# A change to a kernel

A Trainium2 kernel in raw Bass. Each change is traced through the code before it is run; then its result is given, and at the end why.

## The inputs

From the reference program:

~~~python
kernel_name = 'mk_adaln_ffn_d2_seqx_r8_1b144c'
~~~

The reference program's inputs, by name, type and shape:

~~~text
x: float32 [16, 128, 128]
cond_64: float32 [16, 64]
fside_16xSxS_0: float32 [16, 128, 128]
mask_BxS_bf1: bool [16, 128]
mask_BxS_bk0: bool [16, 128]
L0_cond_g_norm: float32 [128]
L0_cond_Wq: float32 [128, 1024]
L0_cond_Wkv: float32 [128, 128]
L0_cond_q_scale: float32 [64]
L0_cond_k_scale: float32 [64]
L0_cond_null_attn_bias: float32 [16]
L0_cond_w0: float32 [1, 128]
L0_cond_b0: float32 [128]
L0_cond_g0: float32 [128]
L0_cond_w1: float32 [128, 128]
L0_cond_b1: float32 [128]
L0_cond_g1: float32 [128]
L0_cond_w2: float32 [128, 16]
L0_cond_b2: float32 [16]
L0_cond_Wout: float32 [1024, 128]
L0_cond_g_out: float32 [128]
L0_ffn_ln1_g: float32 [128]
L0_ffn_ln1_b: float32 [128]
L0_ffn_w1: float32 [512, 128]
L0_ffn_b1: float32 [512]
L0_ffn_ln2_g: float32 [512]
L0_ffn_ln2_b: float32 [512]
L0_ffn_w2: float32 [128, 512]
L0_ffn_b2: float32 [128]
L1_cond_g_in: float32 [128]
L1_cond_null_attn_bias: float32 [16]
L1_cond_Wq: float32 [128, 1024]
L1_cond_Wkv: float32 [128, 128]
L1_cond_Wo: float32 [1024, 128]
L1_cond_g_out: float32 [128]
L1_ffn_gate_w: float32 [8, 128]
L1_ffn_gate_b: float32 [8]
L1_ffn_W1: float32 [8, 128, 512]
L1_ffn_b1: float32 [8, 512]
L1_ffn_W2: float32 [8, 512, 128]
L1_ffn_b2: float32 [8, 128]
~~~

## The kernel

This version passes the check below. Parts that the changes do not touch are left out, as marked.

~~~python
from contextlib import ExitStack
import concourse.bass as bass
from concourse import mybir
F32 = mybir.dt.float32
BF16 = mybir.dt.bfloat16
U32 = mybir.dt.uint32
I32 = mybir.dt.int32
U8 = mybir.dt.uint8
ALU = mybir.AluOpType
ACT = mybir.ActivationFunctionType
X_AXIS = mybir.AxisListType.X
P = 128
NB = 16
HEADS = 16
DH = 64
HIDDEN = 512
FB = HIDDEN // P
EXPERTS = 8
CAP = 320
# ... lines 20 to 31 left out
QB = 32
QUADS = NB // 4
UNITS = P // QB
KEYS = P + 2
# ... lines 36 to 45 stand in the diff
LN_EPS = 1e-5
def build(nc, a, out):
    ctx = ExitStack()
    with ctx:
        def sb(name, shape, dt=F32):
            return ctx.enter_context(nc.sbuf_tensor(name, shape, dt))
        def pb(name, shape, dt=F32):
            return ctx.enter_context(nc.psum_tensor(name, shape, dt))
        def sem(name):
            return ctx.enter_context(nc.semaphore(name))
        def dram(name, shape, dt=F32):
# ... lines 57 to 63 stand in the diff
        Y = sb("Y", [P, NB, ROW])
        ident = sb("ident", [P, P])
        ones = sb("ones", [P, P])
        ones_bf = sb("ones_bf", [P, P], BF16)
        before_bf = sb("before_bf", [P, P], BF16)
        rows = sb("rows", [P, P])
        cols = sb("cols", [P, P])
        Wq = [sb("Wq0", [P, HEADS * DH]), sb("Wq1", [P, HEADS * DH])]
        Wkv = [sb("Wkv0", [P, P]), sb("Wkv1", [P, P])]
        Wkk = sb("Wkk", [P, 2, DH])
        Wo = [sb("Wo0", [P, 8, P]), sb("Wo1", [P, 8, P + EXPERTS])]
        bias = [sb("bias0", [P, BIAS_AT[-1]]), sb("bias1", [P, BIAS_AT[-1]])]
        nullb = [sb("nullb0", [P, 4]), sb("nullb1", [P, 4])]
        mask_u8 = [sb("mask0_u8", [P, NB * P], U8), sb("mask1_u8", [P, NB * P], U8)]
        mask = [sb("mask0", [P, NB, KEYS], BF16), sb("mask1", [P, NB, KEYS], BF16)]
        g_out = [sb("g_out0", [P, P]), sb("g_out1", [P, P])]
        kqs = sb("kqs", [P, DH])
        qs_row = sb("qs_row", [P, DH])
        nk_row = sb("nk_row", [P, DH])
        vnull = sb("vnull", [P, DH])
        nk0 = sb("nk0", [P, 1])
        w1_raw = sb("w1_raw", [P, FB, P])
        w2_raw = sb("w2_raw", [P, FB, P])
        w1T = sb("w1T", [P, HIDDEN])
# ... lines 88 to 92 left out
        tern = sb("tern", [P, 2, HIDDEN])
        wabs = sb("wabs", [P, 2])
        wmean = sb("wmean", [P, 2])
        wscale = sb("wscale", [P, 2])
        fb2 = sb("fb2", [P, P])
        rel_rows = sb("rel_rows", [P, 5, P])
        rel_w1 = sb("rel_w1", [P, P])
        rel_w2 = sb("rel_w2", [P, HEADS])
        rel_b2 = sb("rel_b2", [HEADS, 1])
        rel_h = sb("rel_h", [P, P])
        rel_n = sb("rel_n", [P, P])
        rel_s = sb("rel_s", [P, P])
        rel_T = sb("rel_T", [P, P])
        rel_tab = sb("rel_tab", [HEADS, 2 * P])
# ... lines 107 to 109 left out
        small = sb("small", [P, 16])
        gate_rows = sb("gate_rows", [EXPERTS, P])
        gated = sb("gated", [P, EXPERTS])
        gate_sum = sb("gate_sum", [P, EXPERTS])
        gate_b = sb("gate_b", [P, EXPERTS])
        mb2 = sb("mb2", [P, EXPERTS, P])
        stats = sb("stats", [P, NB, 6])
        mv = sb("mv", [P, NB, 2])
        ve = sb("ve", [P, NB])
        rstd = sb("rstd", [P, NB])
        o_st = sb("o_st", [P, 2, 6])
        o_mv = sb("o_mv", [P, 2, 2])
# ... lines 122 to 198 left out
        psT = pb("psT", [P, 2, 512])
        psQ = pb("psQ", [P, 2, 512])
        psO = pb("psO", [P, 512])
        psA = pb("psA", [P, 512])
# ... lines 203 to 205 left out
        psH = [[psQ[:, 0, :], psQ[:, 1, :]], [psO[:], psA[:]]]
        C_GN0, C_GIN1, C_LN1G, C_LN1B, C_LN2G, C_LN2B, C_MB1 = 0, 1, 2, 3, 4, 8, 12
        C_VN, C_NK, C_QS, C_KS, C_GO1, C_FB1 = 44, 45, 46, 47, 48, 49
        N_ROWS = 53
        rows_in = sem("rows_in")
        x_in = sem("x_in")
# ... lines 212 to 217 stand in the diff
        rel_out = sem("rel_out")
        rel_in = sem("rel_in")
        scratch_out = sem("scratch_out")
        const_done = sem("const_done")
        pool_step = sem("pool_step")
        dve_step = sem("dve_step")
# ... lines 224 to 228 left out
        s = {n: sem(n) for n in names}
        for n in ["cols_psum", "wabs_ready", "rel_s_ready", "rel_n_ready", "rel_psum", "rel_T_ready",
                  "tern_ready", "ternT_psum", "masks_ready", "setup_read", "ffnw_ready", "cols_ready"]:
            s[n] = sem(n)
# ... lines 233 to 246 left out
        def unit_bias(layer, u):
            return bias[layer][:, BIAS_AT[u]:BIAS_AT[u + 1]].rearrange(
                "p (h e k) -> p h e k", h=2, e=2)
# ... lines 250 to 256 left out
        def over(eng, count, body, first=2, last=2):
            for t in range(first):
                body(t, t % 2)
            with eng.Fori(first // 2, (count - last) // 2) as k:
                body(2 * k, 0)
                body(2 * k + 1, 1)
            for t in range(count - last, count):
                body(t, t % 2)
# ... lines 265 to 275 left out
        def no(t, value):
            return isinstance(t, int) and t == value
        @block.sync
        def _(sp):
            n_rows = 0
            def row(name, r0, n=1, k=P, at_col=0):
                nonlocal n_rows
                src = a[name]
                src = at(src, src.offset, [[k, n], [1, k]])
                sp.dma_start(rows[r0:r0 + n, at_col:at_col + k], src).then_inc(rows_in, 16)
                n_rows += 1
            def spread(dst, name, k, done, offset=0):
                src = a[name]
# ... lines 289 to 299 stand in the diff
            row("L0_ffn_ln1_b", C_LN1B)
            row("L0_ffn_ln2_g", C_LN2G, 4)
            row("L0_ffn_ln2_b", C_LN2B, 4)
# ... lines 303 to 355 stand in the diff
                                     at(fs, ((8 * hh + 2 * m) * P + QB * u) * P,
                                        [[P, QB], [P * P, 2], [1, WIDTH[u] - 1]])).then_inc(table_in, 16)
            def clear_slots(c):
                sp.dma_start(at(slot_d[c], 0, [[ROW, P], [P * ROW, SLOTS // P], [1, ROW]]),
                             empty[:].unsqueeze(1).broadcast_to([P, SLOTS // P, ROW])).then_inc(scratch_out, 16)
            def clear_back(c):
                for r in range(0, NB, 4):
                    sp.dma_start(at(back_d[c], r * P * P, [[P, P], [P * P, 4], [1, P]]),
                                 zero_row[:]).then_inc(scratch_out, 16)
            def load_expert(e, i):
                sp.dma_start(eW1[i][:], a["L1_ffn_W1"][e]).then_inc(s[f"e_w{i}"], 16)
                sp.dma_start(eW2[i][:], a["L1_ffn_W2"][e].rearrange("(j p) d -> p j d", p=P)).then_inc(
                    s[f"e_w{i}"], 16)
            def load_slots(e, i):
                for t0, t1, p0, p1, c, r0 in PIECES:
                    src = slot_d[c][bass.ds(e * CAP + r0, (t1 - t0) * (p1 - p0)), :].rearrange(
                        "(t p) r -> p t r", p=p1 - p0)
                    sp.dma_start(xb[i][p0:p1, t0:t1, :], src).then_inc(s[f"e_x{i}"], 16)
            def spread_values(layer):
                def batch(b, i):
                    B = b + NB * layer
                    sp.wait_ge(s["v_ready"], B + 1)
                    for g in range(4):
                        sp.dma_start(vp_u0[i][QB * g:QB * (g + 1), g // 2, DH * (g % 2):DH * (g % 2 + 1)],
                                     vp[i][0:QB, :]).then_inc(s[f"vp_in{i}"], 16)
# ... lines 381 to 393 stand in the diff
            for c in range(TOPK):
                sp.wait_ge(s[f"slots_out{c}"], 16 * NB)
            load_slots(0, 0)
            load_slots(1, 1)
            with sp.Fori(0, EXPERTS // 2 - 1) as k:
                for i in range(2):
# ... lines 400 to 404 left out
                    load_expert(e + 2, i)
            for c in range(TOPK):
                sp.wait_ge(s[f"e_sent{c}"], 16 * 3 * EXPERTS)
            for q in range(4):
                for c in range(TOPK):
                    src = at(back_d[c], 4 * q * P * P, [[P, P], [P * P, 4], [1, P]])
                    sp.dma_start(back[:, c, 4 * q:4 * q + 4, :], src).then_inc(s[f"back_in{q}"], 16)
            out_v = out.rearrange("b n d -> n b d")
            for q in range(4):
                sp.wait_ge(s["z_step"], 2 * (q + 1))
                sp.dma_start(out_v[:, 4 * q:4 * q + 4, :], X[:, 4 * q:4 * q + 4, :]).then_inc(
# ... lines 416 to 418 left out
        def _(pool):
            pool.memset(ident[:], 0.0).then_inc(const_done, 1)
            pool.memset(ones[:], 1.0).then_inc(const_done, 1)
            pool.memset(ones_bf[:], 1.0).then_inc(const_done, 1)
            pool.memset(half[:], -0.5).then_inc(const_done, 1)
# ... lines 424 to 431 stand in the diff
                pool.memset(vp_u0[i][:], 0.0).then_inc(const_done, 1)
                pool.memset(vp_u1[i][:], 0.0).then_inc(const_done, 1)
            pool.memset(w2g[:, :, P:P + 1], 1.0 / HIDDEN).then_inc(const_done, 1)
            pool.wait_ge(const_done, 16)
            pool.affine_select(ident[:], ident[:], pattern=[[-1, P]], compare_op=ALU.not_equal, fill=1.0,
                               base=0, channel_multiplier=1).then_inc(const_done, 1)
            pool.affine_select(before_bf[:], ones_bf[:], pattern=[[1, P]], compare_op=ALU.is_gt, fill=0.0,
                               base=0, channel_multiplier=-1).then_inc(const_done, 1)
            pool.iota(pos_i[:], pattern=[[0, 1]], base=P - 1, channel_multiplier=-1).then_inc(const_done, 1)
            pool.iota(io_i[:], pattern=[[1, EXPERTS]], base=0, channel_multiplier=0).then_inc(const_done, 1)
            pool.iota(trash_i[:], pattern=[[0, 1]], base=SLOTS, channel_multiplier=1).then_inc(const_done, 1)
            pool.iota(tok_i[:], pattern=[[P, NB]], base=0, channel_multiplier=1).then_inc(const_done, 1)
            pool.iota(ept[:], pattern=[[0, 1]], base=TOKENS, channel_multiplier=1).then_inc(const_done, 1)
            pool.wait_ge(const_done, CONSTS)
            pool.tensor_copy(empty[:, ID_AT:ID_AT + 1].bitcast(I32), ept[:]).then_inc(scratch_out, 1)
            pool.tensor_copy(Y[:, :, ID_AT:ID_AT + 1].bitcast(I32), tok_i[:].unsqueeze(2)).then_inc(scratch_out, 1)
# ... lines 448 to 460 stand in the diff
                    v = unit_bias(1, u)[QB * m:QB * (m + 1)].rearrange("p h e k -> p (h e) k")[:, :, 1:WIDTH[u]]
                    pool.affine_select(v, v, pattern=[[0, 4], [-1, WIDTH[u] - 1]], compare_op=ALU.is_ge,
                                       fill=FAR, base=QB * u, channel_multiplier=1).then_inc(pool_step, 1)
                pool.wait_ge(pool_step, k + 1)
            def q_rsqrt(b, h):
                lo, hi = ((0, 9), (9, HEADS + 1))[h]
                apart(pool, (s["q_floor"], 2 * b + h + 1))
                rsqrt(qrn[:, lo:hi], qssc[:, lo:hi], hi - lo, s["rn_ready"])
            def values_set(layer, b, i):
# ... lines 470 to 472 left out
                pool.tensor_tensor(vp[i][:], kvs[:, DH:P], vnull[:], ALU.subtract).then_inc(s["v_ready"], 1)
# ... lines 474 to 496 left out
            def attention_first():
                def batch(b, i):
                    first, last = no(b, 0), no(b, NB - 1)
                    if not first:
                        q_rsqrt(b, 1)
                        values_set(0, b, i)
                    if not last:
                        mask_bias(0, b + 1, 0, 1 - i)
                        mask_bias(0, b + 1, 1, 1 - i)
# ... lines 506 to 521 stand in the diff
                def batch(b, i):
                    if not no(b, NB - 1):
                        for u in range(UNITS):
                            mask_bias(1, b + 1, u, 1 - i)
                        values_set(1, b + 1, 1 - i)
                    if not (no(b, 0) or no(b, 1)):
                        output_rstd(b - 2, i)
                    if isinstance(b, int) and b >= NB - 3:
                        for t in range(3 * (b - NB + 3), 3 * (b - NB + 4)):
                            scatter(t, 0)
                    if no(b, 1):
# ... lines 533 to 545 left out
            def f_squares(g):
                for h in range(2):
                    pool.wait_ge(s["f_sq"], 4 * g + 2 * h + 2)
                    pool.tensor_tensor(sq[2 * h], sq[2 * h], sq[2 * h + 1], ALU.add).then_inc(s["f_add"], 1)
                pool.wait_ge(s["f_add"], 2 * g + 2)
                held(pool, s["f_o_psum"], 4 * (g - 1))
                pool.tensor_tensor(ssum[:, g % 2, :], sq[0], sq[2], ALU.add).then_inc(s["f_ss"], 1)
            def f_scale(g):
                pool.wait_ge(s["f_var"], g + 1)
                rsqrt(zrstd[:], zve[:], 4, s["f_rstd"])
            def f_input_rstd(g):
                pool.wait_ge(s["x_var"], g + 1)
                rsqrt(rstd[:, 4 * g:4 * g + 4], ve[:, 4 * g:4 * g + 4], 4, s["x_rstd"])
            dense_rstd(QUADS - 1)
            for g in range(QUADS):
                f_squares(g)
# ... lines 562 to 567 stand in the diff
            f_scale(QUADS - 1)
            attention_second()
            for t in range(*GROUPS[2]):
                scatter(t, 2)
            def send(e, i):
                for n, (t, p0, p1, c) in enumerate(SENDS):
                    sent = 16 * 3 * e + 16 * (n // 2)
                    apart(pool, (s["e_y"], TILES * e + t + 1), (s[f"e_sent{c}"], sent))
                    pool.indirect_dma_start(back_d[c], bass.IndirectOffsetOnAxis(
                        tags[i][0:p1 - p0, t if p0 == 0 else TILES, 0:1].bitcast(U32), 0), yb[i][p0:p1, t, :],
                                            None).then_inc(s[f"e_sent{c}"], 16)
            over(pool, EXPERTS, send)
# ... lines 580 to 607 stand in the diff
                held(pe, s["y_done"], B - 3)
                held(pe, s["v_read"], B)
# ... lines 610 to 614 left out
                pe.transpose(psA[:, 0:P], xn[:, i, :], ident[:]).then_inc(s["xnT_psum"], 1)
            def project_values(b, i):
                pe.wait_ge(s["xnT_ready"], b + 1)
                held(pe, s["kk_ready"], b)
                pe.matmul(psA[:, P:2 * P], xnT[i][:], Wkv[0][:], start=True, stop=True).then_inc(s["kv_psum"], 1)
# ... lines 620 to 721 left out
            def attention_first():
                def batch(b, i):
                    first, last = no(b, 0), no(b, NB - 1)
                    turn_queries(b, 1)
# ... lines 726 to 731 stand in the diff
                    if not first:
                        values_pair(b - 1, 1 - i)
                    if not last:
                        project_heads(b + 1, 1, 1 - i)
# ... lines 736 to 741 stand in the diff
                    if not first:
                        values(b - 1, 1 - i)
                    scores(0, b, 3, i)
                    if not last and not no(b, NB - 2):
                        turn_input(0, b + 2, i)
                    if not last:
# ... lines 748 to 763 stand in the diff
                gate_rows_T()
                turn_probs(NB - 1, 3, 1)
                values(NB - 1, 1)
                project(0, NB - 1, 1, False)
            def attention_second():
                def batch(b, i):
                    B = b + NB
                    first, last = no(b, 0), no(b, NB - 1)
                    for u in range(UNITS):
                        scores(1, b, u, i)
                        if u < 2 and not first:
# ... lines 775 to 887 left out
            def expert(e, i):
# ... lines 889 to 899 left out
                for c in range(2):
                    held(pe, s["e_y_add"], 2 * e - 1 + c)
                    for n, t in enumerate(SIDES[c]):
# ... lines 903 to 907 left out
            over(pe, EXPERTS, expert)
        @block.scalar
        def _(act):
# ... lines 911 to 923 stand in the diff
                for j in range(FB):
                    m = act.activation(w2g[:, j, 0:P], w2T[:, j, :], ACT.Copy,
                                       scale=cols[:, C_LN2G + j:C_LN2G + j + 1])
                m.then_inc(s["f_w2g"], 1)
            def gate_WoT():
                act.wait_ge(s["ss_step"], 2 * NB)
                for h in range(2):
                    act.wait_ge(s["g_T_psum"], h + 2)
                    act.copy(WoT[:, 4 * h:4 * h + 4, :].rearrange("p j d -> p (j d)"), psQ[:, h, :]).then_inc(
# ... lines 933 to 970 left out
            def weights(n, u):
                for g in range(4):
                    act.wait_ge(s["scores_ready"], 4 * n + g + 1)
                    v = sc[u][:, g // 2, g % 2, :]
                    m = act.activation(v, v, ACT.Exp, bias=negmax[:, u, g:g + 1], scale=-1.0,
                                       accum_out=psum_row[:, u, g:g + 1])
# ... lines 977 to 987 left out
            def attention_first():
                def batch(b, i):
                    first, last = no(b, 0), no(b, NB - 1)
# ... lines 991 to 995 left out
                    if not first:
# ... lines 997 to 1001 left out
                    if not first:
                        weights_T(b - 1, 3, 1 - i)
                    weights(4 * b + 1, 1)
                    weights(4 * b + 2, 2)
                    if not last and not no(b, NB - 2):
# ... lines 1007 to 1019 stand in the diff
                weights_T(NB - 1, 2, 1)
                down_scaled()
                gate_WoT()
                weights_T(NB - 1, 3, 1)
            def attention_second():
                def batch(b, i):
                    B = b + NB
                    n = 4 * B
                    first, last = no(b, 0), no(b, NB - 1)
                    for u in range(UNITS):
# ... lines 1030 to 1094 left out
            def expert(e, i):
# ... lines 1096 to 1100 left out
                if not no(e, EXPERTS - 1):
# ... lines 1102 to 1104 left out
            over(act, EXPERTS, expert)
            scaled(EXPERTS - 1, 1, 1)
        @block.vector
        def _(dve):
            steps = 0
            def step(ins):
                nonlocal steps
# ... lines 1112 to 1193 stand in the diff
                mean, r = normed(b)
                dve.tensor_scalar(xn[:, i, :], X[:, b, :], mean, r, ALU.subtract, ALU.mult).then_inc(
                    s["xn_ready"], 1)
            def values_in(layer, b, i):
# ... lines 1198 to 1204 left out
                if layer == 0:
                    dve.tensor_copy(kvs[:], psA[:, P:2 * P]).then_inc(s["v_read"], 1)
                else:
                    v0 = V_AT[1]
                    dve.tensor_copy(kvs[:, DH:P], psA[:, v0:v0 + DH]).then_inc(s["v_read"], 1)
# ... lines 1210 to 1216 left out
            def sum_squares(b, h):
                lo, hi = (0, 9) if h == 0 else (9, HEADS + 1)
                dve.wait_ge(s["sq_ready"], 2 * b + h + 1)
                dve.tensor_reduce(qss[:, lo:hi], qsq[:, lo:hi, :], X_AXIS, ALU.add).then_inc(s["ss_step"], 1)
            def floored(b, h):
                lo, hi = (0, 9) if h == 0 else (9, HEADS + 1)
                apart(dve, (s["ss_step"], 2 * b + h + 1))
                dve.tensor_scalar(qssc[:, lo:hi], qss[:, lo:hi], 1e-24, None, ALU.max).then_inc(s["q_floor"], 1)
# ... lines 1225 to 1231 left out
            def biased(n, u, i):
                apart(dve, (s["probs_ready"], n - 3), (s["bias_ready"], n + 1), (s["scores_psum"], n + 1))
                for g in range(4):
                    h, e = g // 2, g % 2
                    dve.tensor_tensor_reduce(sc[u][:, h, e, :], unit_psum(u)[:, h, e, :], unit_masked(i, u)[:, h, e, :],
                                             -1.0, -FAR, ALU.add, ALU.min,
                                             accum_out=negmax[:, u, g:g + 1]).then_inc(s["scores_ready"], 1)
# ... lines 1239 to 1286 left out
            def rescale(b, i):
                dve.wait_ge(s["n_step"], 2 * b + 1)
                dve.tensor_scalar(Y[:, b, 0:P + EXPERTS], centred[:], o_rs[:, i:i + 1], None, ALU.mult).then_inc(
                    s["n_step"], 1)
            def dense_stats(g):
                quad = slice(4 * g, 4 * g + 4)
                dve.wait_ge(s["y_done"], 4 * g + 4)
                for t in range(4 * g, 4 * g + 4):
                    ins = dve.bn_stats(stats[:, t, :], Y[:, t, 0:P])
                step(ins)
                for t in range(4 * g, 4 * g + 4):
                    ins = dve.bn_aggr(mv[:, t, :], stats[:, t, :])
                step(ins)
                dve.wait_ge(s["o_small"], 4 * g + 4)
                dve.tensor_tensor(hve[:, quad], hvs[:, quad], mv[:, quad, 1], ALU.add).then_inc(s["h_var"], 1)
            def attention_first():
                def batch(b, i):
                    n = 4 * b
# ... lines 1305 to 1316 stand in the diff
                        sum_squares(b + 1, 0)
# ... lines 1318 to 1324 stand in the diff
                    divide(b, 0)
                    if not last:
                        queries_norm(b + 1, 0)
                        sum_squares(b + 1, 1)
                    else:
# ... lines 1330 to 1335 stand in the diff
                    if reads:
                        moments(b - 2, i)
                    if not last:
                        keys_in(b + 1, 1 - i)
                    else:
                        dense_stats(1)
# ... lines 1342 to 1355 stand in the diff
                divide(NB - 1, 2)
                outputs(NB - 2, 1, 0)
# ... lines 1358 to 1371 left out
            def attention_second():
                def batch(b, i):
                    B = b + NB
                    n = 4 * B
                    first, last = no(b, 0), no(b, NB - 1)
# ... lines 1377 to 1612 left out
~~~

## The check

Each version is built for the chip and then run in the instruction-level simulator with its race detector on. The run must end, and the outputs must be finite and agree with the reference within bounds. A version can fail by a data race, a semaphore race, a deadlock, NaN or inf, wrong values, a read of memory that it has not written, or a refusal by the build. The simulator fills memory that was never written with NaN and refuses most reads of bytes that still belong to an earlier tile. The race detector takes semaphore waits and drains, with what follows from them, as order. Queue order serves between TensorE's matmuls and transposes, except in the row-tile case below; on another engine it does not order a compute instruction's write after an earlier compute instruction's read, whatever the distance. It also counts as data races, when nothing orders them, two engines on one PSUM bank and 32-partition quadrant, reads included; two matmuls from different row tiles of one tiling mode into one bank and quadrant; and two Pool instructions in which different Q7 cores both read or both write the same 16 partitions, the cores being counted from each operand's start partition. A wait on an engine's compute instruction covers its earlier compute instructions. Most reads of SBUF or PSUM bytes last written under another tensor's name are refused, padding included.

## Change 1, to the kernel above

~~~diff
--- before.py
+++ after.py
@@ -36,10 +36,11 @@
 WIDTH = [QB * (u + 1) + 1 for u in range(UNITS)]
 BIAS_AT = [4 * sum(WIDTH[:u]) for u in range(UNITS + 1)]
 CONSTS = 23
-ROWS_DMAS = 17
-BCAST_DMAS = 14
+ROWS_DMAS = 13
+BCAST_DMAS = 6
 LATE_DMAS = 6
-REL_DMAS = 8
+REL_ROW = 6 * QB
+REL_USED = 5 * QB
 SCRATCH_ALL = 2 + 16 * (TOPK + TOPK * NB // 4)
 FAR = -1e30
 MASKED = -1e20
@@ -57,7 +58,7 @@
             return nc.dram_tensor(name, shape, dt).ap()
         def at(ap, offset, dims):
             return bass.AP(ap.tensor, offset, dims)
-        rel_d = dram("rel_scratch", (HEADS, QB, 2 * P))
+        rel_d = dram("rel_scratch", ((HEADS - 1) * QB * (REL_ROW - 1) + QB * REL_ROW,))
         slot_d = [dram(f"slot_rows{c}", (SLOTS + P, ROW)) for c in range(TOPK)]
         back_d = [dram(f"choice_rows{c}", (BACK, P)) for c in range(TOPK)]
         X = sb("X", [P, NB, P])
@@ -212,6 +213,9 @@
         bcast_in = sem("bcast_in")
         late_in = sem("late_in")
         net_in = sem("net_in")
+        net2_in = sem("net2_in")
+        att0_in = sem("att0_in")
+        mask1_in = sem("mask1_in")
         ffnw_in = sem("ffnw_in")
         attw_in = sem("attw_in")
         table_in = sem("table_in")
@@ -289,11 +293,15 @@
                 sp.dma_start(dst, at(src, src.offset + offset, [[0, P], [1, k]])).then_inc(done, 16)
             for i, name in enumerate(("L0_cond_w0", "L0_cond_b0", "L0_cond_g0", "L0_cond_b1",
                                       "L0_cond_g1")):
-                spread(rel_rows[:, i, :], name, P, net_in)
-            sp.dma_start(rel_w1[:], a["L0_cond_w1"]).then_inc(net_in, 16)
-            sp.dma_start(rel_w2[:], a["L0_cond_w2"]).then_inc(net_in, 16)
-            sp.dma_start(rel_b2[:], at(a["L0_cond_b2"], 0, [[1, HEADS], [1, 1]])).then_inc(net_in, 16)
+                spread(rel_rows[:, i, :], name, P, net_in if i < 3 else net2_in)
+            sp.dma_start(rel_w1[:], a["L0_cond_w1"]).then_inc(net2_in, 16)
+            sp.dma_start(rel_w2[:], a["L0_cond_w2"]).then_inc(net2_in, 16)
+            for he in range(4):
+                sp.dma_start(rel_b2[4 * he:4 * he + 4, :],
+                             at(a["L0_cond_b2"], 8 * (he // 2) + he % 2, [[2, 4], [1, 1]])).then_inc(net2_in, 16)
             sp.dma_start(X[:], a["x"].rearrange("b n d -> n b d")).then_inc(x_in, 16)
+            sp.dma_start(Wkv[0][:], a["L0_cond_Wkv"]).then_inc(att0_in, 16)
+            sp.dma_start(Wq[0][:], a["L0_cond_Wq"]).then_inc(att0_in, 16)
             row("L0_cond_g_norm", C_GN0)
             row("L1_cond_g_in", C_GIN1)
             row("L0_ffn_ln1_g", C_LN1G)
@@ -303,53 +311,55 @@
             row("L1_ffn_b1", C_MB1, 32)
             row("L1_cond_g_out", C_GO1)
             row("L0_ffn_b1", C_FB1, 4)
-            for d in range(2):
-                c = a["cond_64"]
-                sp.dma_start(rows[C_VN:C_VN + 1, d * DH:(d + 1) * DH], c[1:2, :]).then_inc(rows_in, 16)
-                sp.dma_start(rows[C_NK:C_NK + 1, d * DH:(d + 1) * DH], c[0:1, :]).then_inc(rows_in, 16)
-                row("L0_cond_q_scale", C_QS, 1, DH, d * DH)
-                row("L0_cond_k_scale", C_KS, 1, DH, d * DH)
-            assert n_rows + 4 == ROWS_DMAS
+            for c0, name, at_row in ((DH, "cond_64", C_VN), (0, "cond_64", C_NK), (0, "L0_cond_q_scale", C_QS),
+                                     (0, "L0_cond_k_scale", C_KS)):
+                sp.dma_start(rows[at_row:at_row + 1, :].rearrange("p (d k) -> p d k", d=2),
+                             at(a[name], c0, [[DH, 1], [0, 2], [1, DH]])).then_inc(rows_in, 16)
+                n_rows += 1
+            assert n_rows == ROWS_DMAS
+            def masked_keys(layer, name, done):
+                sp.dma_start(mask_u8[layer][:].bitcast(U32),
+                             at(a[name], 0, [[0, P], [1, NB * P // 4]])).then_inc(done, 16)
+            def null_bias(layer, done):
+                src = a[f"L{layer}_cond_null_attn_bias"]
+                for m in range(4):
+                    sp.dma_start(nullb[layer][QB * m:QB * (m + 1), :].rearrange("p (h e) -> p h e", e=2),
+                                 at(src, 2 * m, [[0, QB], [8, 2], [1, 2]])).then_inc(done, 16)
             spread(kqs[:], "L0_cond_k_scale", DH, bcast_in)
             spread(qs_row[:], "L0_cond_q_scale", DH, bcast_in)
             spread(nk_row[:], "cond_64", DH, bcast_in)
             spread(vnull[:], "cond_64", DH, bcast_in, DH)
-            for layer, name in enumerate(("mask_BxS_bf1", "mask_BxS_bk0")):
-                sp.dma_start(mask_u8[layer][:].bitcast(U32),
-                             at(a[name], 0, [[0, P], [1, NB * P // 4]])).then_inc(bcast_in, 16)
-            for layer in range(2):
-                src = a[f"L{layer}_cond_null_attn_bias"]
-                for m in range(4):
-                    sp.dma_start(nullb[layer][QB * m:QB * (m + 1), :].rearrange("p (h e) -> p h e", e=2),
-                                 at(src, 2 * m, [[0, QB], [8, 2], [1, 2]])).then_inc(bcast_in, 16)
-            assert BCAST_DMAS == 4 + 2 + 8
-            sp.wait_ge(rel_out, 1)
-            sp.dma_start(rel_d, rel_tab[:].unsqueeze(1).broadcast_to([HEADS, QB, 2 * P])).then_inc(rel_out, 16)
-            for layer in range(2):
-                wo = a["L0_cond_Wout" if layer == 0 else "L1_cond_Wo"]
-                sp.dma_start(Wq[layer][:], a[f"L{layer}_cond_Wq"]).then_inc(attw_in, 16)
-                sp.dma_start(Wkv[layer][:], a[f"L{layer}_cond_Wkv"]).then_inc(attw_in, 16)
-                sp.dma_start(Wo[layer][:, :, 0:P], wo.rearrange("(j p) d -> p j d", p=P)).then_inc(attw_in, 16)
-            for e in range(2):
-                sp.dma_start(Wkk[:, e, :], a["L1_cond_Wkv"][:, 0:DH]).then_inc(attw_in, 16)
+            masked_keys(0, "mask_BxS_bf1", bcast_in)
             sp.dma_start(w1_raw[:], a["L0_ffn_w1"].rearrange("(j p) d -> p j d", p=P)).then_inc(ffnw_in, 16)
             sp.dma_start(w2_raw[:], a["L0_ffn_w2"].rearrange("p (j h) -> p j h", j=FB)).then_inc(ffnw_in, 16)
+            sp.wait_ge(rel_out, 1)
+            sp.dma_start(at(rel_d, 0, [[QB * (REL_ROW - 1), HEADS], [REL_ROW, QB], [1, REL_USED]]),
+                         rel_tab[:, 0:REL_USED].unsqueeze(1).broadcast_to([HEADS, QB, REL_USED])).then_inc(
+                             rel_out, 16)
+            null_bias(0, bcast_in)
+            masked_keys(1, "mask_BxS_bk0", mask1_in)
+            null_bias(1, mask1_in)
             sp.wait_ge(rel_out, 17)
             for u in range(UNITS):
-                for m in range(4):
-                    for hh in range(2):
-                        sp.dma_start(unit_bias(0, u)[QB * m:QB * (m + 1), hh, :, 1:WIDTH[u]],
-                                     at(rel_d, (8 * hh + 2 * m) * QB * 2 * P + P - 1 - QB * u,
-                                        [[2 * P - 1, QB], [QB * 2 * P, 2], [1, WIDTH[u] - 1]])).then_inc(
-                                            rel_in, 16)
-            spread(fb2[:], "L0_ffn_b2", P, late_in)
-            spread(g_out[0][:], "L0_cond_g_out", P, late_in)
-            spread(g_out[1][:], "L1_cond_g_out", P, late_in)
-            spread(gate_b[:], "L1_ffn_gate_b", EXPERTS, late_in)
-            spread(mb2[:].rearrange("p e d -> p (e d)"), "L1_ffn_b2", EXPERTS * P, late_in)
-            sp.dma_start(gate_rows[:], a["L1_ffn_gate_w"]).then_inc(late_in, 16)
-            fs = a["fside_16xSxS_0"]
-            for u in range(UNITS):
+                v = unit_bias(0, u).rearrange("p h e k -> p (h e) k")
+                sp.dma_start(v[:, :, 1:WIDTH[u]],
+                             at(rel_d, P - 1 - QB * u, [[REL_ROW - 1, P], [P * (REL_ROW - 1), 4], [1, WIDTH[u] - 1]])
+                             ).then_inc(rel_in, 16)
+            sp.dma_start(Wo[0][:, :, 0:P], a["L0_cond_Wout"].rearrange("(j p) d -> p j d", p=P)).then_inc(attw_in, 16)
+            def later_weights():
+                spread(g_out[0][:], "L0_cond_g_out", P, late_in)
+                sp.dma_start(Wq[1][:], a["L1_cond_Wq"]).then_inc(attw_in, 16)
+                sp.dma_start(Wkv[1][:], a["L1_cond_Wkv"]).then_inc(attw_in, 16)
+                sp.dma_start(Wo[1][:, :, 0:P], a["L1_cond_Wo"].rearrange("(j p) d -> p j d", p=P)).then_inc(attw_in, 16)
+                for e in range(2):
+                    sp.dma_start(Wkk[:, e, :], a["L1_cond_Wkv"][:, 0:DH]).then_inc(attw_in, 16)
+                spread(fb2[:], "L0_ffn_b2", P, late_in)
+                spread(g_out[1][:], "L1_cond_g_out", P, late_in)
+                spread(gate_b[:], "L1_ffn_gate_b", EXPERTS, late_in)
+                spread(mb2[:].rearrange("p e d -> p (e d)"), "L1_ffn_b2", EXPERTS * P, late_in)
+                sp.dma_start(gate_rows[:], a["L1_ffn_gate_w"]).then_inc(late_in, 16)
+            def second_table(u):
+                fs = a["fside_16xSxS_0"]
                 for m in range(4):
                     for hh in range(2):
                         sp.dma_start(unit_bias(1, u)[QB * m:QB * (m + 1), hh, :, 1:WIDTH[u]],
@@ -381,13 +391,17 @@
                     for e in range(2):
                         sp.dma_start(vp_u1[i][DH * e:DH * (e + 1), DH * e:DH * (e + 1)],
                                      vp[i][0:DH, :]).then_inc(s[f"vp_in{i}"], 16)
-                    if layer == 0 and isinstance(b, int) and b in (2, 3):
-                        clear_slots(b - 2)
-                    if layer == 0 and isinstance(b, int) and b in (4, 5):
-                        clear_back(b - 4)
-                    if layer == 0 and isinstance(b, int) and b in (6, 7):
-                        load_expert(b - 6, b - 6)
-                over(sp, NB, batch, 2 if layer else 8)
+                    if layer == 0 and no(b, 0):
+                        later_weights()
+                    if layer == 0 and isinstance(b, int) and 1 <= b <= UNITS:
+                        second_table(b - 1)
+                    if layer == 0 and isinstance(b, int) and b in (5, 6):
+                        clear_slots(b - 5)
+                    if layer == 0 and isinstance(b, int) and b in (7, 8):
+                        clear_back(b - 7)
+                    if layer == 0 and isinstance(b, int) and b in (9, 10):
+                        load_expert(b - 9, b - 9)
+                over(sp, NB, batch, 2 if layer else 12)
             sp.wait_ge(scratch_out, 2)
             spread_values(0)
             spread_values(1)
@@ -424,8 +438,8 @@
             pool.memset(rel_tab[:], FAR).then_inc(const_done, 1)
             pool.memset(kk[0][:], 0.0).then_inc(const_done, 1)
             pool.memset(kk[1][:], 0.0).then_inc(const_done, 1)
-            pool.memset(mask[0][:], 0.0).then_inc(const_done, 1)
-            pool.memset(mask[1][:], 0.0).then_inc(const_done, 1)
+            pool.memset(mask[0][:, :, 0:1], 0.0).then_inc(const_done, 1)
+            pool.memset(mask[1][:, :, 0:1], 0.0).then_inc(const_done, 1)
             pool.memset(empty[:], 0.0).then_inc(const_done, 1)
             pool.memset(zero_row[:], 0.0).then_inc(const_done, 1)
             for i in range(2):
@@ -448,13 +462,16 @@
             def rsqrt(dst, src, k, done, count=1):
                 pool.tensor_tensor(dst, src, half[:, 0:k], ALU.pow).then_inc(done, count)
             for n, (dst, src, k) in enumerate(((small[:, 1:2], small[:, 0:1], 1), (small[:, 3:4], small[:, 2:3], 1),
-                                               (rstd[:], ve[:], NB), (small[:, 5:6], small[:, 4:5], 1))):
+                                               (rstd[:, 0:4], ve[:, 0:4], 4), (small[:, 5:6], small[:, 4:5], 1))):
                 pool.wait_ge(s["ln_var"], n + 1)
                 rsqrt(dst, src, k, s["ln_rstd"])
+            def other_rstd():
+                pool.wait_ge(s["ln_var"], 5)
+                rsqrt(rstd[:, 4:NB], ve[:, 4:NB], NB - 4, s["ln_rstd"])
             def hide(b):
                 pool.wait_ge(table_in, 16 * 32)
                 pool.wait_ge(s["v_ready"], b + 1)
-                for k in {3: range(0, 4), NB - 2: range(4, 10), NB - 1: range(10, 16)}[b]:
+                for k in {6: range(0, 4), NB - 2: range(4, 10), NB - 1: range(10, 16)}[b]:
                     u, m = k // 4, k % 4
                     if k:
                         pool.wait_ge(pool_step, k)
@@ -506,16 +523,18 @@
                         mask_bias(0, b + 1, 2, 1 - i)
                         q_rsqrt(b + 1, 0)
                         mask_bias(0, b + 1, 3, 1 - i)
-                    if isinstance(b, int) and b in (3, NB - 2, NB - 1):
+                    if no(b, 1):
+                        other_rstd()
+                    if isinstance(b, int) and b in (6, NB - 2, NB - 1):
                         hide(b)
                 q_rsqrt(0, 0)
                 q_rsqrt(0, 1)
                 values_set(0, 0, 0)
-                pool.wait_ge(rel_in, 16 * 32)
+                pool.wait_ge(rel_in, 16 * UNITS)
                 pool.wait_ge(s["masks_ready"], 1)
                 for u in range(UNITS):
                     mask_bias(0, 0, u, 0)
-                over(pool, NB, batch, 4, 2)
+                over(pool, NB, batch, 8, 2)
                 for g in range(QUADS - 1):
                     dense_rstd(g)
             def attention_second():
@@ -562,6 +581,7 @@
                 if g:
                     f_scale(g - 1)
                     f_input_rstd(g - 1)
+            pool.wait_ge(s["masks_ready"], 2)
             for u in range(UNITS):
                 mask_bias(1, 0, u, 0)
             values_set(1, 0, 0)
@@ -580,28 +600,28 @@
         @block.tensor
         def _(pe):
             pe.wait_ge(const_done, CONSTS)
-            pe.wait_ge(net_in, 16 * REL_DMAS)
             pe.wait_ge(s["rel_s_ready"], 1)
             pe.transpose(psQ[:, 0, 0:P], rel_s[:], ident[:]).then_inc(s["rel_psum"], 1)
+            pe.wait_ge(net2_in, 16 * 8)
             pe.wait_ge(s["rel_T_ready"], 1)
             pe.matmul(psQ[:, 0, P:2 * P], rel_T[:], rel_w1[:], start=True, stop=True).then_inc(s["rel_psum"], 1)
             pe.wait_ge(s["rel_s_ready"], 2)
             pe.transpose(psQ[:, 0, 2 * P:3 * P], rel_s[:], ident[:]).then_inc(s["rel_psum"], 1)
             pe.wait_ge(s["rel_T_ready"], 2)
-            pe.matmul(psQ[0:HEADS, 0, 3 * P:4 * P], rel_w2[:], rel_T[:], start=True, stop=True).then_inc(
+            pe.matmul(psQ[0:HEADS, 0, 3 * P:4 * P], rel_w2[:].rearrange("p (h m e) -> p h e m", h=2, e=2), rel_T[:], start=True, stop=True).then_inc(
                 s["rel_psum"], 1)
             pe.wait_ge(rows_in, 16 * ROWS_DMAS)
             pe.transpose(psA[:, 0:N_ROWS], rows[0:N_ROWS, :], ident[0:N_ROWS, 0:N_ROWS]).then_inc(s["cols_psum"], 1)
-            pe.wait_ge(s["wabs_ready"], 2)
-            pe.matmul(psO[:, 0:2], ones[:], wabs[:], start=True, stop=True).then_inc(s["cols_psum"], 1)
             pe.wait_ge(s["cols_ready"], 1)
+            def sum_ternary():
+                pe.wait_ge(s["wabs_ready"], 2)
+                pe.matmul(psO[:, 0:2], ones[:], wabs[:], start=True, stop=True).then_inc(s["cols_psum"], 1)
             def turn_ternary():
-                pe.wait_ge(s["tern_ready"], 2)
-                for i in range(2):
+                for i, out in enumerate((psO, psT[:, 1, :])):
+                    pe.wait_ge(s["tern_ready"], i + 1)
                     for j in range(FB):
-                        m = pe.transpose(psT[:, i, j * P:(j + 1) * P], tern[:, i, j * P:(j + 1) * P], ident[:])
-                m.then_inc(s["ternT_psum"], 1)
-                pe.wait_ge(s["ffnw_ready"], 2)
+                        m = pe.transpose(out[:, j * P:(j + 1) * P], tern[:, i, j * P:(j + 1) * P], ident[:])
+                    m.then_inc(s["ternT_psum"], 1)
             def turn_input(layer, b, i):
                 B = b + NB * layer
                 pe.wait_ge(s["xn_ready"], B + 1)
@@ -726,6 +746,8 @@
                     if not last:
                         project_values(b + 1, 1 - i)
                         project_heads(b + 1, 0, 1 - i)
+                    if no(b, 1):
+                        pe.wait_ge(s["ffnw_ready"], 2)
                     if not first:
                         turn_probs(b - 1, 2, 1 - i)
                     scores(0, b, 0, i)
@@ -736,6 +758,8 @@
                     scores(0, b, 1, i)
                     if not first:
                         turn_probs(b - 1, 3, 1 - i)
+                    if no(b, 2):
+                        pe.wait_ge(attw_in, 16 * 6)
                     if not first and not no(b, 1):
                         project(0, b - 2, i, not last)
                     scores(0, b, 2, i)
@@ -748,16 +772,18 @@
                         turn_keys(b + 1, 1 - i)
                         turn_queries(b + 1, 0)
                     turn_pair(b, i)
-                pe.wait_ge(attw_in, 16 * 8)
+                    if first:
+                        turn_ternary()
+                pe.wait_ge(att0_in, 16 * 2)
                 turn_input(0, 0, 0)
                 project_values(0, 0)
                 project_heads(0, 0, 0)
                 project_heads(0, 1, 0)
                 turn_input(0, 1, 1)
+                sum_ternary()
                 turn_keys(0, 0)
                 turn_queries(0, 0)
-                turn_ternary()
-                over(pe, NB, batch, 2, 2)
+                over(pe, NB, batch, 4, 2)
                 turn_probs(NB - 1, 2, 1)
                 project(0, NB - 2, 0, False)
                 values_pair(NB - 1, 1)
@@ -911,13 +937,15 @@
             for n in range(2):
                 act.wait_ge(s["rel_n_ready"], n + 1)
                 act.activation(rel_s[:], rel_n[:], ACT.Silu).then_inc(s["rel_s_ready"], 1)
-            act.wait_ge(ffnw_in, 32)
-            for i, w in enumerate((w1_raw, w2_raw)):
-                act.activation(tern[:, i, :], w[:].rearrange("p j d -> p (j d)"), ACT.Abs,
-                               accum_out=wabs[:, i:i + 1]).then_inc(s["wabs_ready"], 1)
+            def ternary_abs():
+                act.wait_ge(ffnw_in, 32)
+                for i, w in enumerate((w1_raw, w2_raw)):
+                    act.activation(tern[:, i, :], w[:].rearrange("p j d -> p (j d)"), ACT.Abs,
+                                   accum_out=wabs[:, i:i + 1]).then_inc(s["wabs_ready"], 1)
             def ternary_T():
                 act.wait_ge(s["ternT_psum"], 1)
-                act.copy(w1T[:], psT[:, 0, :]).then_inc(s["ffnw_ready"], 1)
+                act.copy(w1T[:], psO[:]).then_inc(s["ffnw_ready"], 1)
+                act.wait_ge(s["ternT_psum"], 2)
                 act.copy(w2T[:].rearrange("p j d -> p (j d)"), psT[:, 1, :]).then_inc(s["ffnw_ready"], 1)
             def down_scaled():
                 act.wait_ge(s["ffnw_ready"], 2)
@@ -1007,13 +1035,15 @@
                         input_T(0, b + 2, i)
                     if not last:
                         keys_T(0, b + 1, 1 - i)
+                    if first:
+                        ternary_T()
                 act.wait_ge(s["cols_ready"], 1)
                 input_T(0, 0, 0)
                 squares(0, 0)
                 squares(0, 1)
+                ternary_abs()
                 keys_T(0, 0, 0)
                 input_T(0, 1, 1)
-                ternary_T()
                 over(act, NB, batch, 2, 2)
                 pair_T(NB - 1, 1)
                 weights(4 * NB - 1, 3)
@@ -1112,82 +1142,79 @@
                 ins.then_inc(dve_step, 1)
                 steps += 1
                 dve.wait_ge(dve_step, steps)
-            def norm_scale(dst, src, n, eps=LN_EPS):
-                dve.tensor_scalar(dst, src, eps, None, ALU.add).then_inc(s["ln_var"], 1)
-                dve.wait_ge(s["ln_rstd"], n)
             dve.wait_ge(const_done, CONSTS)
             step(dve.tensor_copy(pos_f[:], pos_i[:]))
             step(dve.tensor_copy(trash[:], trash_i[:]))
             step(dve.tensor_copy(io_f[:], io_i[:]))
-            dve.wait_ge(net_in, 16 * REL_DMAS)
+            dve.wait_ge(net_in, 16 * 3)
             def rel_norm(n, g):
-                step(dve.bn_stats(stats[:, 0, :], rel_h[:]))
-                step(dve.bn_aggr(mv[:, 0, :], stats[:, 0, :]))
-                norm_scale(small[:, 2 * n:2 * n + 1], mv[:, 0, 1:2], n + 1)
-                step(dve.tensor_scalar(rel_n[:], rel_h[:], mv[:, 0, 0:1], small[:, 2 * n + 1:2 * n + 2],
+                step(dve.bn_stats(o_st[:, 0, :], rel_h[:]))
+                step(dve.bn_aggr(o_mv[:, 0, :], o_st[:, 0, :]))
+                dve.tensor_scalar(small[:, 2 * n:2 * n + 1], o_mv[:, 0, 1:2], LN_EPS, None, ALU.add).then_inc(
+                    s["ln_var"], 1)
+                dve.wait_ge(s["ln_rstd"], n + 1)
+                step(dve.tensor_scalar(rel_n[:], rel_h[:], o_mv[:, 0, 0:1], small[:, 2 * n + 1:2 * n + 2],
                                        ALU.subtract, ALU.mult))
                 dve.tensor_tensor(rel_n[:], rel_n[:], g, ALU.mult).then_inc(s["rel_n_ready"], 1)
+            def input_moments(lo, hi):
+                for t in range(lo, hi):
+                    ins = dve.bn_stats(stats[:, t, :], X[:, t, :])
+                step(ins)
+                for t in range(lo, hi):
+                    ins = dve.bn_aggr(mv[:, t, :], stats[:, t, :])
+                step(ins)
+                dve.tensor_scalar(ve[:, lo:hi], mv[:, lo:hi, 1], LN_EPS, None, ALU.add).then_inc(s["ln_var"], 1)
             step(dve.scalar_tensor_tensor(rel_h[:], rel_rows[:, 0, :], pos_f[:], rel_rows[:, 1, :],
                                           ALU.mult, ALU.add))
             rel_norm(0, rel_rows[:, 2, :])
             dve.wait_ge(s["rel_psum"], 1)
             dve.tensor_copy(rel_T[:], psQ[:, 0, 0:P]).then_inc(s["rel_T_ready"], 1)
             dve.wait_ge(s["rel_psum"], 2)
+            dve.wait_ge(net2_in, 16 * 8)
             step(dve.tensor_tensor(rel_h[:], psQ[:, 0, P:2 * P], rel_rows[:, 3, :], ALU.add))
             rel_norm(1, rel_rows[:, 4, :])
+            dve.wait_ge(x_in, 16)
+            input_moments(0, 4)
             dve.wait_ge(s["rel_psum"], 3)
             dve.tensor_copy(rel_T[:], psQ[:, 0, 2 * P:3 * P]).then_inc(s["rel_T_ready"], 1)
             dve.wait_ge(s["rel_psum"], 4)
             step(dve.tensor_scalar(rel_tab[:, 0:P], psQ[0:HEADS, 0, 3 * P:4 * P], rel_b2[:], None, ALU.add))
             dve.tensor_copy(half[:, 18:19], half[:, 19:20]).then_inc(rel_out, 1)
-            dve.wait_ge(x_in, 16)
-            for t in range(NB):
-                ins = dve.bn_stats(stats[:, t, :], X[:, t, :])
-            step(ins)
-            for t in range(NB):
-                ins = dve.bn_aggr(mv[:, t, :], stats[:, t, :])
-            step(ins)
-            dve.tensor_scalar(ve[:], mv[:, :, 1], LN_EPS, None, ALU.add).then_inc(s["ln_var"], 1)
-            dve.wait_ge(bcast_in, 16 * BCAST_DMAS)
-            dve.wait_ge(s["cols_psum"], 1)
-            dve.tensor_copy(cols[:, 0:N_ROWS], psA[:, 0:N_ROWS]).then_inc(s["cols_ready"], 1)
-            dve.wait_ge(s["cols_ready"], 1)
-            step(dve.tensor_tensor(rel_h[:, 0:DH], nk_row[:], nk_row[:], ALU.mult))
-            step(dve.tensor_reduce(small[:, 6:7], rel_h[:, 0:DH], X_AXIS, ALU.add))
-            step(dve.tensor_scalar(small[:, 7:8], small[:, 6:7], 1e-24, None, ALU.max))
-            norm_scale(small[:, 4:5], small[:, 7:8], 4, 0.0)
-            step(dve.tensor_tensor(nk0[:], cols[:, C_NK:C_NK + 1], small[:, 5:6], ALU.mult))
-            step(dve.tensor_tensor(nk0[:], nk0[:], cols[:, C_QS:C_QS + 1], ALU.mult))
-            step(dve.scalar_tensor_tensor(nk0[:], nk0[:], 8.0, cols[:, C_KS:C_KS + 1], ALU.mult, ALU.mult))
             def null_keys(column):
                 for i in range(2):
                     for e in range(2):
                         half_of = slice(DH * e, DH * (e + 1))
                         dve.tensor_copy(kk[i][half_of, e, 0:1], column[half_of]).then_inc(s["kk_null"], 1)
-            null_keys(nk0[:])
-            step(dve.tensor_tensor(kqs[:], kqs[:], qs_row[:], ALU.mult))
-            step(dve.tensor_scalar(kqs[:], kqs[:], 8.0, None, ALU.mult))
-            for layer in range(2):
+            def null_key_start():
+                step(dve.tensor_tensor(rel_h[:, 0:DH], nk_row[:], nk_row[:], ALU.mult))
+                step(dve.tensor_reduce(small[:, 6:7], rel_h[:, 0:DH], X_AXIS, ALU.add))
+                dve.tensor_scalar(small[:, 4:5], small[:, 6:7], 1e-24, None, ALU.max).then_inc(s["ln_var"], 1)
+            def null_key_end():
+                dve.wait_ge(s["ln_rstd"], 4)
+                step(dve.tensor_tensor(nk0[:], cols[:, C_NK:C_NK + 1], small[:, 5:6], ALU.mult))
+                step(dve.tensor_tensor(nk0[:], nk0[:], cols[:, C_QS:C_QS + 1], ALU.mult))
+                step(dve.scalar_tensor_tensor(nk0[:], nk0[:], 8.0, cols[:, C_KS:C_KS + 1], ALU.mult, ALU.mult))
+                null_keys(nk0[:])
+            def mask_values(layer):
                 step(dve.tensor_scalar(mask[layer][:, :, 1:P + 1],
                                        mask_u8[layer][:].rearrange("p (b k) -> p b k", k=P), -MASKED, MASKED,
                                        ALU.mult, ALU.add))
-            for layer in range(2):
                 for u in range(UNITS):
                     ins = dve.tensor_copy(unit_bias(layer, u)[:, :, :, 0],
                                           nullb[layer][:].rearrange("p (h e) -> p h e", e=2))
-            ins.then_inc(s["masks_ready"], 1)
+                ins.then_inc(s["masks_ready"], 1)
             def normed(t):
                 return mv[:, t, 0:1], rstd[:, bass.ds(t, 1)]
-            def ternary():
-                dve.wait_ge(s["cols_psum"], 2)
-                step(dve.tensor_scalar(wmean[:], psO[:, 0:2], 1.0 / (HIDDEN * P), 1e-5, ALU.mult, ALU.max))
-                step(dve.reciprocal(wscale[:], wmean[:]))
-                for i, w in enumerate((w1_raw, w2_raw)):
-                    flat_w = w[:].rearrange("p j d -> p (j d)")
-                    step(dve.tensor_scalar(tern[:, i, :], flat_w, wscale[:, i:i + 1], 0.5, ALU.mult, ALU.is_gt))
-                    step(dve.tensor_scalar(z[:, i, :], flat_w, wscale[:, i:i + 1], -0.5, ALU.mult, ALU.is_lt))
-                    dve.tensor_tensor(tern[:, i, :], tern[:, i, :], z[:, i, :], ALU.subtract).then_inc(
-                        s["tern_ready"], 1)
+            def ternary(i, w):
+                if i == 0:
+                    dve.wait_ge(s["cols_psum"], 2)
+                    step(dve.tensor_scalar(wmean[:], psO[:, 0:2], 1.0 / (HIDDEN * P), 1e-5, ALU.mult, ALU.max))
+                    step(dve.reciprocal(wscale[:], wmean[:]))
+                flat_w = w[:].rearrange("p j d -> p (j d)")
+                step(dve.tensor_scalar(tern[:, i, :], flat_w, wscale[:, i:i + 1], 0.5, ALU.mult, ALU.is_gt))
+                step(dve.tensor_scalar(z[:, i, :], flat_w, wscale[:, i:i + 1], -0.5, ALU.mult, ALU.is_lt))
+                dve.tensor_tensor(tern[:, i, :], tern[:, i, :], z[:, i, :], ALU.subtract).then_inc(
+                    s["tern_ready"], 1)
             def input_norm(layer, b, i):
                 B = b + NB * layer
                 held(dve, s["xnT_psum"], B - 1)
@@ -1305,12 +1332,16 @@
                     first, last = no(b, 0), no(b, NB - 1)
                     reads = not first and not no(b, 1)
                     queries_norm(b, 1)
-                    if not first:
+                    if first:
+                        ternary(0, w1_raw)
+                    else:
                         divide(b - 1, 2)
                     if reads:
                         outputs(b - 2, 1, i)
                     if not first:
                         biased(n - 1, 3, 1 - i)
+                    if no(b, 2):
+                        dve.wait_ge(s["ln_rstd"], 5)
                     if not last and not no(b, NB - 2):
                         input_norm(0, b + 2, i)
                     if not last:
@@ -1318,7 +1349,9 @@
                         values_in(0, b + 1, 1 - i)
                         floored(b + 1, 0)
                     biased(n, 0, i)
-                    if not first:
+                    if first:
+                        ternary(1, w2_raw)
+                    else:
                         divide(b - 1, 3)
                         outputs(b - 1, 0, 1 - i)
                     biased(n + 1, 1, i)
@@ -1330,6 +1363,8 @@
                         dense_stats(0)
                     if reads:
                         out_stats(0, b - 2, i)
+                    if no(b, 1):
+                        input_moments(4, NB)
                     if not last:
                         floored(b + 1, 1)
                     biased(n + 2, 2, i)
@@ -1342,14 +1377,25 @@
                     if reads:
                         out_centred(b - 2, i)
                     divide(b, 1)
+                dve.wait_ge(s["ln_rstd"], 3)
                 input_norm(0, 0, 0)
+                dve.wait_ge(s["cols_psum"], 1)
+                dve.tensor_copy(cols[:, 0:N_ROWS], psA[:, 0:N_ROWS]).then_inc(s["cols_ready"], 1)
                 input_norm(0, 1, 1)
-                ternary()
+                dve.wait_ge(bcast_in, 16 * (BCAST_DMAS + 3))
+                null_key_start()
+                mask_values(0)
+                step(dve.tensor_tensor(kqs[:], kqs[:], qs_row[:], ALU.mult))
+                step(dve.tensor_scalar(kqs[:], kqs[:], 8.0, None, ALU.mult))
+                dve.wait_ge(s["cols_ready"], 1)
+                sum_squares(0, 0)
                 values_in(0, 0, 0)
-                sum_squares(0, 0)
+                floored(0, 0)
                 sum_squares(0, 1)
-                floored(0, 0)
+                null_key_end()
                 floored(0, 1)
+                dve.wait_ge(mask1_in, 16 * 5)
+                mask_values(1)
                 keys_in(0, 0)
                 queries_norm(0, 0)
                 over(dve, NB, batch, 4, 2)
~~~

### Trace

1. The diff, in order.
- Constants: `ROWS_DMAS` 13, `BCAST_DMAS` 6, `REL_ROW` 192, `REL_USED` 160; `REL_DMAS` goes.
- `rel_d` becomes flat; new semaphores `net2_in`, `att0_in`, `mask1_in`.
- SP: small loads split over these, `rel_b2` in four parts, `Wkv[0]`/`Wq[0]` early, four `rows` DMAs fused, new `rel_d` write and read patterns, later weights and table 1 moved into `spread_values(0)`.
- Pool: mask memset only on column 0; `rstd` split 0:4 and 4:16; `hide` at 6; `masks_ready` 2 before layer 1.
- PE: permuted `rel_w2`; ternary sum and transposes later, in `psO` and `psT[:, 1, :]`; later `attw_in` wait.
- ACT: `ternary_abs` and `ternary_T` move.
- DVE: moments on `o_st`/`o_mv`, `input_moments`, null key and masks split per layer, ternary in batch 0.

2. DMA counts. `net_in` gets i = 0, 1, 2, so 3; DVE waits 48. `net2_in` gets 2 rows, w1, w2 and four b2 parts, so 8; PE and DVE wait 128. Old rows were 17 = 9 other `row` calls + 4 + 4; now 9 + 4 = 13. `bcast_in`: four spreads, one mask, four null-bias parts = 9, and the wait is `16 * (BCAST_DMAS + 3)` = 144. `mask1_in`: 1 + 4 = 5. `attw_in`: Wo0, Wq1, Wkv1, Wo1, two Wkk = 6, waited as 96. `late_in`: g_out0, fb2, g_out1, gate_b, mb2, gate_rows = 6. `rel_in`: 4, waited as `16 * UNITS`. Every count is the exact full total.

3. Does the flat `rel_d` hold all that is read? Size 15·32·191 + 32·192 = 97824. Writes: slot s at 6112s, row q at 192q, 160 elements; the last is 192·31 + 159 = 6111, so slots do not overlap. Read: partition p = 32m + q starts at 191p = 6112m + 191q, plus 4·6112·(2h+e), plus 127 − 32u + k. That is slot 4(2h+e)+m, row q, index 127 − 32u − q + k. For u=3, q=31, k=0 the index is 0; for q=0, k=32u+31 it is 158, below 160. No gap is touched.

4. Do slots carry the right head? The wanted head is 8h+2m+e. `rel_w2[:].rearrange("p (h m e) -> p h e m", h=2, e=2)` puts head 8h+2m+e at output row 4(2h+e)+m. `rel_b2[4*he...]` reads offset `8 * (he // 2) + he % 2` with step 2, the same map. The stationary operand becomes a partition dim plus three free dims with steps 8, 1, 2, sixteen elements. The Trainium skill (SBUF) describes an operand as start address plus a 4-D step/count layout with later dims stepping elements; this fits. The builder's own handling is unseen, a small residual risk.

5. The `rows` sources `[[DH,1],[0,2],[1,DH]]` repeat only the source; destination elements are named once. Offset 64 is row 1 of `cond_64`, 0 is row 0. Values match.

6. Mask: KEYS is 130; columns 0 (Pool) and 1..128 (DVE `mask_values`) are written, 129 never. The largest WIDTH is 129, columns 0..128. The body of `mask_bias` is left out; a read limited to WIDTH never meets column 129, and bias tables are WIDTH wide. `masks_ready` rises to 1 for layer 0 and 2 for layer 1; Pool waits 2 before `mask_bias(1, 0, ...)`. `hide(6)` writes only columns 1 onward of bias 1, while DVE writes column 0. Disjoint.

7. `ln_var`/`ln_rstd` order. DVE: rel 1, rel 2, moments 0:4 gives 3, null key 4, moments 4:16 gives 5. Pool consumes 1..4 in the opening loop and 5 in `other_rstd`. DVE waits 3 before `input_norm(0,0)`; batches 0 and 1 normalise inputs 2 and 3 from rstd 0:4; batch 2 waits 5 before input 4. In DVE batch 1 `input_moments` comes after `biased(n-1,3)` and `queries_norm(2,0)`; Pool passes `q_rsqrt(2,0)` and `mask_bias(0,2,3)` before asking for ln_var 5. `queries_norm(2,1)` in DVE batch 2 needs Pool batch 2, reachable because 5 was already raised. No cycle.

8. Could scratch be overwritten too early? `rel_h[:, 0:DH]` is rewritten after the stepped tensor_scalar that last read it. `o_st`/`o_mv` next serve at batch 2, after stepped reads. X is read at batch 1, where neither `outputs(0, 0, ...)`, which comes in that batch before the moments, nor the moments, which take tiles 4..15, write it. Closed either way.

9. Opening of attention. PE: `turn_input(0,0)`, `project_values`, both heads, then `turn_input(0,1,1)` held on `v_read` 1. DVE reaches `values_in` after `sum_squares(0,0)`, which needs only ACT `squares(0,0)`. ACT then runs `ternary_abs`; `ffnw_in` DMAs are issued before SP's `rel_out` wait. `sum_ternary` gets wabs 2. `keys_in` and `queries_norm` follow null keys and `mask1_in`, whose DMAs need only `rel_out` 1, raised earlier. `kk` null columns precede `keys_in` on DVE, so later key semaphores cover them. `psA`: the cols copy ends before PE passes `cols_ready`. The psQ relative reads also precede it.

10. Ternary PSUM. Sum to `psO[:, 0:2]`; DVE reads after `cols_psum` 2 and steps, then raises tern_ready 1. PE rewrites psO only after that. ACT reads psO after `ternT_psum` 1 while PE writes psT bank 1: different banks, then waits 2 for it. In batch 1 PE waits `ffnw_ready` 2 before `turn_probs(0,2)` and before any `project` at batch 2. Is psT bank 1 touched by `turn_queries(1,1)` or `turn_pair(0,0)`? Their bodies are left out. The printed wait stands immediately before the first `turn_probs`, but the bank choice cannot be confirmed. Whether `z` shares storage with a batch-0 buffer is left out too.

11. ACT's `ternary_T` ends batch 0 and PE's `turn_ternary` follows `turn_pair(0,0)`, which rests on batch-0 weights and DVE divides, all ahead of it. `tern_ready` 2 comes mid-batch 0. Nothing waits in a circle.

12. SP: `over(sp, ..., 12)` gives 0..11, then 12, 13 in one trip, then 14, 15. Table DMAs sit at b = 1..4, needing v_ready 5; Pool's `hide(6)` follows v_ready 7. `later_weights` needs v_ready 1; PE asks for attw_in at b = 2. Pool's first=8 covers b = 6; PE's 4 covers b = 2. First `late_in` waits are left out; none is printed in the prologue before v_ready 1.

13. Weighing: counts, addresses, head order and waits agree. The riskiest new access is the ternary transposes into `psO` and `psT[:, 1, :]` during attention; `pe.wait_ge(s["ffnw_ready"], 2)` before `turn_probs(0, 2)` and `project(0, 0)` closes it as far as printed. The unseen psT users are the main doubt, a data race if any. The forecast is a pass.

Verdict before the run: it passes the check (chance of passing: 75 in 100).

### Result

The version was refused by the build.

~~~text
ValueError: Your last dimension for in_L0_cond_b2 ap.ap=[[2, 4]] isn't contiguous! This results in O(n) DMAs for 1 element each. Fix or silence with `dma_start(..., allow_slow_non_contiguous=True)` or `with nc.allow_non_contiguous_dma(reason=...)`, which add [1, 1] padding
  line 1657, in kernel: build(nc, aps, out)
  line 282, in build: @block.sync
  line 300, in _: sp.dma_start(rel_b2[4 * he:4 * he + 4, :],
~~~

## Trying a fix

The message names the source of a DMA, `in_L0_cond_b2`, and gives its pattern as `[[2, 4]]`: four elements, two apart, with no contiguous last dimension. The change set this off by cutting the `rel_b2` load into four parts, each with `[[2, 4], [1, 1]]`; the unit dimension is gone from the printed pattern. The old `[[1, HEADS], [1, 1]]` stepped by one and was accepted. Row 4(2h+e)+m needs head 8h+2m+e, so consecutive rows always skip a head. A repair must keep that order without a stepped run. Sixteen one-element loads do so and leave the permuted `rel_w2`, `rel_tab` and flat `rel_d` intact. `net2_in` then receives 2 + 1 + 1 + 16 = 20 DMAs, so both its waits must change. No other printed new DMA has a stepped last dimension.

~~~diff
--- before.py
+++ after.py
@@ -297,7 +297,8 @@
             sp.dma_start(rel_w1[:], a["L0_cond_w1"]).then_inc(net2_in, 16)
             sp.dma_start(rel_w2[:], a["L0_cond_w2"]).then_inc(net2_in, 16)
-            for he in range(4):
-                sp.dma_start(rel_b2[4 * he:4 * he + 4, :],
-                             at(a["L0_cond_b2"], 8 * (he // 2) + he % 2, [[2, 4], [1, 1]])).then_inc(net2_in, 16)
+            for r in range(HEADS):
+                sp.dma_start(rel_b2[r:r + 1, :],
+                             at(a["L0_cond_b2"], 8 * (r // 8) + 2 * (r % 4) + r // 4 % 2,
+                                [[1, 1], [1, 1]])).then_inc(net2_in, 16)
             sp.dma_start(X[:], a["x"].rearrange("b n d -> n b d")).then_inc(x_in, 16)
             sp.dma_start(Wkv[0][:], a["L0_cond_Wkv"]).then_inc(att0_in, 16)
@@ -603,5 +604,5 @@
             pe.wait_ge(s["rel_s_ready"], 1)
             pe.transpose(psQ[:, 0, 0:P], rel_s[:], ident[:]).then_inc(s["rel_psum"], 1)
-            pe.wait_ge(net2_in, 16 * 8)
+            pe.wait_ge(net2_in, 16 * 20)
             pe.wait_ge(s["rel_T_ready"], 1)
             pe.matmul(psQ[:, 0, P:2 * P], rel_T[:], rel_w1[:], start=True, stop=True).then_inc(s["rel_psum"], 1)
@@ -1171,5 +1172,5 @@
             dve.tensor_copy(rel_T[:], psQ[:, 0, 0:P]).then_inc(s["rel_T_ready"], 1)
             dve.wait_ge(s["rel_psum"], 2)
-            dve.wait_ge(net2_in, 16 * 8)
+            dve.wait_ge(net2_in, 16 * 20)
             step(dve.tensor_tensor(rel_h[:], psQ[:, 0, P:2 * P], rel_rows[:, 3, :], ALU.add))
             rel_norm(1, rel_rows[:, 4, :])
~~~

Each `rel_b2` load now moves one element, so no stepped run is left, and row 4(2h+e)+m still gets head 8h+2m+e. Both waits ask for the full 320. The build stopped at this line, so later novelties remain untested: the four-dimensional `rel_w2` operand, the fused `rows` sources, the flat `rel_d` patterns and the ternary use of `psO` and `psT`. A one-element pattern is a smaller risk. A pass is somewhat more likely than not. Chance of passing: 62 in 100.

The patched version was refused by the build.

~~~text
AssertionError: matmul: the stationary operand (lhsT) lowers to [[16, 128], [8, 2], [1, 2], [2, 4]], which must be a [K, M] pattern with exactly one free dimension (got 4 dims including the partition dim); slice or rearrange lhsT so its free dims merge (the compiler back end: "RHS AP can only have one free dimension")
  line 1658, in kernel: build(nc, aps, out)
  line 601, in build: @block.tensor
  line 612, in _: pe.matmul(psQ[0:HEADS, 0, 3 * P:4 * P], rel_w2[:].rearrange("p (h m e) -> p h e m", h=2, e=2), rel_T[:], start=True, stop=True).then_inc(
~~~

### A second try, on top of the first

The first fault is gone: the build passes the `rel_b2` loads and stops at a fault they hid, in the fourth relative matmul. Its stationary operand lowers to four dims: one partition dim of 128, then free dims of 2, 2 and 4 with steps 8, 1 and 2. Only one free dim is allowed. Those steps come from the change's `"p (h m e) -> p h e m"` on `rel_w2`, and they cannot merge. The repair must supply the reordered columns as sixteen contiguous ones. A reordering DMA would again have a stepped last dim, so DVE copies them, once `net2_in` has landed, into `rel_rows[:, 0, 0:HEADS]`. That row's only printed read is stepped earlier. PE then waits for `rel_T_ready` 2, raised by a later DVE instruction, which covers the copies.

~~~diff
--- before.py
+++ after.py
@@ -610,5 +610,5 @@
             pe.transpose(psQ[:, 0, 2 * P:3 * P], rel_s[:], ident[:]).then_inc(s["rel_psum"], 1)
             pe.wait_ge(s["rel_T_ready"], 2)
-            pe.matmul(psQ[0:HEADS, 0, 3 * P:4 * P], rel_w2[:].rearrange("p (h m e) -> p h e m", h=2, e=2), rel_T[:], start=True, stop=True).then_inc(
+            pe.matmul(psQ[0:HEADS, 0, 3 * P:4 * P], rel_rows[:, 0, 0:HEADS], rel_T[:], start=True, stop=True).then_inc(
                 s["rel_psum"], 1)
             pe.wait_ge(rows_in, 16 * ROWS_DMAS)
@@ -1173,4 +1173,7 @@
             dve.wait_ge(s["rel_psum"], 2)
             dve.wait_ge(net2_in, 16 * 20)
+            for h in range(2):
+                step(dve.tensor_copy(rel_rows[:, 0, 8 * h:8 * h + 8].rearrange("p (e m) -> p e m", e=2),
+                                     rel_w2[:, 8 * h:8 * h + 8].rearrange("p (m e) -> p e m", e=2)))
             step(dve.tensor_tensor(rel_h[:], psQ[:, 0, P:2 * P], rel_rows[:, 3, :], ALU.add))
             rel_norm(1, rel_rows[:, 4, :])
~~~

The stationary operand now has one free dim of 16 at step 1, and column 4(2h+e)+m holds head 8h+2m+e, matching `rel_b2`. Each copy has only two free dims, takes no new memory and is waited by `step`; no semaphore total that PE waits for changes. What remains is the code that the build has not reached or the simulator has not run: the ternary PSUM use with unseen neighbours, and the new waits. A pass is more likely than not. Chance of passing: 70 in 100.

The patched version passed the check.

The patched version passed (it was not run on a chip), so the two patches together cure both faults: the first the stepped bias source, the second the stationary operand. No run tested the second without the first. "consecutive rows always skip a head" is false: rows 7 and 8 hold heads 7 and 8. "A repair must keep that order without a stepped run" and "The repair must supply the reordered columns" are too strong: the first message offers switches that allow the stepped load, and both operands could stay in head order and the `rel_d` write reorder (the latter was not run). The patched version gives up the four grouped bias loads and adds two copies on DVE.

## Why change 1 failed

Two rules decide the case, both from the builder. In raw Bass, as here, a stepped last dimension of more than one element on a DMA's DRAM side is refused unless the kernel allows it with one of the two switches that the message names; the Trainium skill's DMA page gives the cost otherwise, one descriptor per element. Outside the DoubleRow modes, a matmul's stationary operand has to lower to one free dimension after merging. Before the change, the bias load stepped by one and `rel_w2[:]` was plain, so both held.

On a chip. The build refuses this version, so no program exists and nothing reaches a chip.

The trace in hindsight. The forecast of a pass was wrong, and both faults lie in step 4. It quoted `rel_b2[4*he...]` "with step 2" and compared only the head map, which is right: a correct address list was taken for an acceptable DMA source. Step 2 counted the four parts rightly without looking at their pattern, and step 5 checked sources that end in `[1, DH]`, which is contiguous.

Step 4 also concluded "this fits" for the permuted stationary operand, from the general operand layout, and called the builder's handling "a small residual risk". The run after the first patch showed that risk to be real: the general layout allows more free dims than the builder takes for `lhsT`. The patched version reorders the columns on DVE and gives the matmul a contiguous slice. Step 13 named the ternary use of `psO` and `psT` as the riskiest part; the patched version keeps it and passes.

To carry over. When a change permutes a small operand, check more than its address map. For a DMA in raw Bass, look at the step of the last dimension of more than one element on the DRAM side, since a trailing `[1, 1]` does not make a stepped run there contiguous; such a run needs the explicit allowance or another layout. For a stationary operand, ask whether its free dims merge into one.
